# A change to a kernel

A Trainium2 kernel in raw Bass. Each change is traced through the code before it is run; then its result is given, and at the end why.

## The inputs

From the reference program:

~~~python
kernel_name = 'mk_adj_ffn_d1_adj_r2_6334aa'
_drawn_inputs = setup_inputs
def setup_inputs(seed: int=0):
    np.random.seed(seed)
    _w = jnp.asarray
    def _rec_inputs():
        import jax
        import jax.numpy as jnp
        _gk = jax.random.key(seed)
        x = -0.0002422 + 1 * jax.random.normal(jax.random.fold_in(_gk, 1), (32, 256, 512), jnp.float32)
        _w = (1.0 + jnp.arange(256, dtype=jnp.float32)) ** (-0.5)
        _w = _w / _w.mean()
        _pij = jnp.clip(0.03125 * _w[:, None] * _w[None, :], 0.0, 1.0)
        _a = jax.random.uniform(jax.random.fold_in(_gk, 2), (32, 256, 256)) < _pij
        adj = _a.astype(jnp.int32)
        return (x, adj)
    x, adj = _rec_inputs()
    def _L0_gnn_setup():
        import jax, jax.numpy as jnp
        import numpy as np
        IN_DIM = 512
        OUT_DIM = 512
        BATCH = 128
        NUM_OBJS = 100
        key = jax.random.key(seed)
        k1, k2, k3, k4, k5 = jax.random.split(key, 5)
        stdv = 1.0 / np.sqrt(OUT_DIM)
        feature = jax.random.normal(k1, (BATCH, NUM_OBJS, IN_DIM), dtype=jnp.float32)
        graph = jax.random.randint(k2, (BATCH, NUM_OBJS, NUM_OBJS), 0, 2, dtype=jnp.int32)
        weight = jax.random.uniform(k3, (IN_DIM, OUT_DIM), dtype=jnp.float32, minval=-stdv, maxval=stdv)
        wq = jax.random.uniform(k4, (IN_DIM, OUT_DIM), dtype=jnp.float32, minval=-stdv, maxval=stdv)
        wk = jax.random.uniform(k5, (IN_DIM, OUT_DIM), dtype=jnp.float32, minval=-stdv, maxval=stdv)
        return {'feature': feature, 'graph': graph, 'weight': weight, 'wq': wq, 'wk': wk}
    _L0_gnn_all = _L0_gnn_setup()
    _L0_gnn_in = {k: v for k, v in _L0_gnn_all.items() if k in ('weight', 'wq', 'wk')}
    del _L0_gnn_all
    def _L0_ffn_setup():
        import jax, jax.numpy as jnp
        import numpy as np
        CAPACITY_FACTOR = 0.5
        NUM_HEADS = 16
        key = jax.random.key(seed)
        ks = jax.random.split(key, 6)
        B, N, D = (4, 2048, 512)
        s = 1.0 / np.sqrt(D)
        return {'token_inputs': jax.random.normal(ks[0], (B, N, D), jnp.float32), 'Wg': jax.random.normal(ks[1], (D, 1), jnp.float32) * s, 'Wq': jax.random.normal(ks[2], (D, D), jnp.float32) * s, 'Wk': jax.random.normal(ks[3], (D, D), jnp.float32) * s, 'Wv': jax.random.normal(ks[4], (D, D), jnp.float32) * s, 'Wo': jax.random.normal(ks[5], (D, D), jnp.float32) * s}
    _L0_ffn_all = _L0_ffn_setup()
    _L0_ffn_in = {k: v for k, v in _L0_ffn_all.items() if k in ('Wg', 'Wq', 'Wk', 'Wv', 'Wo')}
    del _L0_ffn_all
    return {'x': x, 'adj': adj, 'L0_gnn_weight': _L0_gnn_in['weight'], 'L0_gnn_wq': _L0_gnn_in['wq'], 'L0_gnn_wk': _L0_gnn_in['wk'], 'L0_ffn_Wg': _L0_ffn_in['Wg'], 'L0_ffn_Wq': _L0_ffn_in['Wq'], 'L0_ffn_Wk': _L0_ffn_in['Wk'], 'L0_ffn_Wv': _L0_ffn_in['Wv'], 'L0_ffn_Wo': _L0_ffn_in['Wo']}
def setup_inputs(seed=0):
    import zlib
    import numpy as np
    out = dict(_drawn_inputs(seed))
    spreads = {}
    factors = {}
    for name, (base, spread) in spreads.items():
        noise = np.random.default_rng([zlib.crc32(name.encode()), seed]).standard_normal(out[name].shape)
        drawn = base * np.exp(spread * noise) if base else spread * noise
        out[name] = jnp.asarray(drawn.astype(out[name].dtype))
    for name, factor in factors.items():
        out[name] = (out[name] * factor).astype(out[name].dtype)
    return out
~~~

## The kernel

This version passes the check below. Parts that the changes do not touch are left out, as marked.

~~~python
import math
from contextlib import ExitStack
import concourse.bass as bass
from concourse import mybir
def gnn_then_routed_attention(nc, x, adj_t, gnn_w, gnn_wq_t, gnn_wk_t, gate_w, wq, wk, wv, wo, out):
    fp32, fp16, i32 = mybir.dt.float32, mybir.dt.float16, mybir.dt.int32
    ALU, ACT, AX = mybir.AluOpType, mybir.ActivationFunctionType, mybir.AxisListType
    BATCHES, TOKENS, DIM = x.shape
    P = 128
    TC = TOKENS // P
    KC = DIM // P
    PICKED = TOKENS // 2
    HEADS = 16
    DH = DIM // HEADS
    GROUPS = P // DH
    EPS = 1e-5
    TINY = 2.0 ** -126
    FOLD = 2.0 ** -15
    assert PICKED == P and TC == 2 and KC == 4 and GROUPS == KC
    ctx = ExitStack()
    with ctx:
        def sb(name, shape, dt=fp32):
            return ctx.enter_context(nc.sbuf_tensor(name, shape, dt))
        def sem(name):
            return ctx.enter_context(nc.semaphore(name))
        def pair(name, shape):
            return [sb(f"{name}_hi", shape, fp16), sb(f"{name}_lo", shape, fp16)]
        NW = 7
        W_SLOTS = 5
# ... lines 30 to 36 left out
        w_pow = sb("w_pow", [P, NW])
        w_rec = sb("w_rec", [P, NW])
        w_scale = sb("w_scale", [P, NW])
        unscale = sb("unscale", [P, 8])
# ... lines 41 to 43 left out
        unscale_out = unscale[:, 6:7]
        gate_row = sb("gate_row", [P, DIM])
        ident = sb("ident", [P, P])
        ident16 = sb("ident16", [P, P], fp16)
        ones = sb("ones", [P, P])
        rank_row = sb("rank_row", [P, P])
        tie = sb("tie", [P, TC, TOKENS])
# ... lines 51 to 54 left out
        x_mid = [sb(f"x_mid{i}", [P, TC, DIM]) for i in range(2)]
# ... lines 56 to 70 left out
        y = pair("y", [P, TC, DIM])
        xn2 = sb("xn2", [P, TC, DIM])
        xn2_s = pair("xn2_s", [P, TC, DIM])
        z_junk = sb("z_junk", [P, TC, DIM])
        z = sb("z", [P, TC])
        z_exp = sb("z_exp", [P, TC])
        z_den = sb("z_den", [P, TC])
        gate = sb("gate", [P, TC])
        gate_out = [sb(f"gate_out{i}", [P, TC]) for i in range(2)]
        cmp_junk = sb("cmp_junk", [P, TC, TOKENS], fp16)
        rank = sb("rank", [P, TC])
        pick = sb("pick", [P, TC, PICKED], fp16)
        pick_t = sb("pick_t", [P, TOKENS], fp16)
        sel_t = pair("sel_t", [P, KC, PICKED])
        q_t = pair("q_t", [P, KC, PICKED])
        k_t = pair("k_t", [P, KC, PICKED])
# ... lines 87 to 94 left out
        o_sum = sb("o_sum", [P, HEADS, DH])
        o_norm = sb("o_norm", [P, HEADS, DH])
        o_t = pair("o_t", [P, KC, PICKED])
        proj = pair("proj", [P, DIM])
        banks = [ctx.enter_context(nc.psum_tensor(f"bank{i}", [P, DIM], fp32)) for i in range(8)]
        S, B = banks[:4], banks[4:]
        ps_xqk = [S[0], S[1]]
        ps_ot = S[2]
        ps_z = B[3]
        ps_pick_t = S[2][:, 0:TOKENS // 2].bitcast(fp16)
        ps_proj = S[3]
        ps_alpha = S[3]
        ps_scores = S
        ps_et = S
        ps_out = [B[0], B[1]]
        ps_sel = [B[2], B[3]]
        ps_q, ps_k, ps_v = B[2], B[3], B[0]
        ps_y = [B[1], B[2]]
# ... lines 113 to 116 left out
        consts_zeroed = sem("consts_zeroed")
        consts_ready = sem("consts_ready")
# ... lines 119 to 168 left out
        x_mid_ready = sem("x_mid_ready")
        z_ready = sem("z_ready")
        z_exp_ready = sem("z_exp_ready")
        z_den_ready = sem("z_den_ready")
        gate_ready = sem("gate_ready")
        gate_out_ready = sem("gate_out_ready")
        z_psum = sem("z_psum")
        rank_ready = sem("rank_ready")
        pick_ready = sem("pick_ready")
        sel_psum = sem("sel_psum")
        sel_hi_ready = sem("sel_hi_ready")
        sel_lo_ready = sem("sel_lo_ready")
        pick_psum = sem("pick_psum")
        pick_t_ready = sem("pick_t_ready")
        q_psum = sem("q_psum")
        q_hi_ready = sem("q_hi_ready")
        q_lo_ready = sem("q_lo_ready")
# ... lines 186 to 204 left out
        ot_hi_ready = sem("ot_hi_ready")
        ot_lo_ready = sem("ot_lo_ready")
        proj_psum = sem("proj_psum")
        proj_hi_ready = sem("proj_hi_ready")
        proj_lo_ready = sem("proj_lo_ready")
        out_psum = sem("out_psum")
        out_ready = sem("out_ready")
        gate_row_loaded = sem("gate_row_loaded")
        w_loaded = [sem(f"w{i}_loaded") for i in range(NW)]
        x_loaded = [sem(f"x_loaded{i}") for i in range(2)]
        adj_loaded = [sem(f"adj_loaded{i}") for i in range(2)]
        out_stored = [sem(f"out_stored{i}") for i in range(2)]
        WGROUPS = [(0, 2), (2, 3), (3, 6), (6, NW)]
        x_view = x.rearrange("b (c p) d -> b p c d", p=P)
        adj_view = adj_t.rearrange("b (c p) n -> b p c n", p=P)
        out_view = out.rearrange("b (c p) d -> b p c d", p=P)
        def periods(engine, period):
            period(0, 0, 0, gnn=True, attn=False, tail=False, nxt=True)
            period(1, 0, 1, gnn=True, attn=True, tail=False, nxt=True)
            with engine.Fori(1, BATCHES // 2 - 1) as half:
                period(half * 2, half, 0, gnn=True, attn=True, tail=True, nxt=True)
                period(half * 2 + 1, half, 1, gnn=True, attn=True, tail=True, nxt=True)
            end = BATCHES // 2
            period(BATCHES - 2, end - 1, 0, gnn=True, attn=True, tail=True, nxt=True)
            period(BATCHES - 1, end - 1, 1, gnn=True, attn=True, tail=True, nxt=False)
            period(BATCHES, end, 0, gnn=False, attn=True, tail=True, nxt=False)
            period(BATCHES + 1, end, 1, gnn=False, attn=False, tail=True, nxt=False)
        def first(t):
            return isinstance(t, int) and t == 0
        def second(t):
            return isinstance(t, int) and t == 1
        def slot(half, par, back):
            return (par - back) % 2, half + (par - back) // 2
        block = ctx.enter_context(nc.Block())
        @block.sync
        def _(sp):
            def load_x(b, buf):
                sp.dma_start(x_in[buf][:, :, :], x_view[b]).then_inc(x_loaded[buf], 16)
            def load_adj(b, buf):
                sp.dma_start(adj_in[buf][:, :, :], adj_view[b]).then_inc(adj_loaded[buf], 16)
            def load_w(i, w):
                sp.dma_start(w_raw[:, i % W_SLOTS, :].rearrange("p (k n) -> p k n", k=KC),
                             w.rearrange("(k p) n -> p k n", p=P)).then_inc(w_loaded[i], 16)
            load_w(0, gnn_wq_t)
            load_w(1, gnn_wk_t)
            load_x(0, 0)
            load_adj(0, 0)
            load_w(2, gnn_w)
            load_x(1, 1)
            load_adj(1, 1)
            sp.dma_start(gate_row[:, :], gate_w.partition_broadcast(P)).then_inc(gate_row_loaded, 16)
            for i, w in ((3, wq), (4, wk), (5, wv), (6, wo)):
                if i >= W_SLOTS:
                    sp.wait_ge(w_lo_ready, i - W_SLOTS + 1)
                load_w(i, w)
            def period(t, half, par, gnn, attn, tail, nxt):
                if nxt and attn:
                    sp.wait_ge(x_mid_ready, (t - 1) * TC + TC)
                    load_x(t + 1, slot(half, par, -1)[0])
                if tail:
                    sp.wait_ge(out_ready, (t - 2) * TC + TC)
                    buf = slot(half, par, 2)[0]
                    sp.dma_start(out_view[t - 2], x_mid[buf][:, :, :]).then_inc(out_stored[buf], 16)
                if gnn and not (isinstance(t, int) and t + 2 >= BATCHES):
                    sp.wait_ge(al_masked_ready, t + 1)
                    load_adj(t + 2, slot(half, par, -2)[0])
            periods(sp, period)
            for buf in range(2):
                sp.wait_ge(out_stored[buf], 16 * (BATCHES // 2))
        @block.gpsimd
        def _(pool):
            pool.memset(half_neg[:, :], -0.5).then_inc(consts_zeroed, 1)
            pool.memset(eps[:, :], EPS).then_inc(consts_zeroed, 1)
            pool.memset(ident[:, :], 0.0).then_inc(consts_zeroed, 1)
            pool.memset(ident16[:, :], 0.0).then_inc(consts_zeroed, 1)
            pool.memset(tie[:, :, :], 0.0).then_inc(consts_zeroed, 1)
            pool.wait_ge(consts_zeroed, 5)
            for m in (ident, ident16):
                pool.affine_select(out=m[:, :], in_=m[:, :], compare_op=ALU.not_equal, fill=1.0, base=0,
                                   pattern=[[-1, P]], channel_multiplier=1).then_inc(consts_ready, 1)
            pool.memset(ones[:, :], 1.0).then_inc(consts_ready, 1)
            pool.iota(rank_row[:, :], pattern=[[1, P]], base=0, channel_multiplier=0,
                      allow_small_or_imprecise_dtypes=True).then_inc(consts_ready, 1)
            pool.affine_select(out=tie[:, :, :], in_=tie[:, :, :], compare_op=ALU.is_ge, fill=-TINY, base=0,
                               pattern=[[-P, TC], [1, TOKENS]], channel_multiplier=-1)\
                .then_inc(consts_ready, 1)
            def inverse_std(n, b, moments_ready, var_ready, rstd_ready):
                pool.wait_ge(moments_ready, b * TC + TC)
                pool.tensor_tensor(var_eps[n][:, :], moments[n][:, :, 1], eps[:, :], ALU.add)\
                    .then_inc(var_ready, 1)
                pool.wait_ge(var_ready, b + 1)
                pool.tensor_tensor(rstd[n][:, :], var_eps[n][:, :], half_neg[:, :], ALU.pow)\
                    .then_inc(rstd_ready, 1)
            def weight_low(i):
                pool.wait_ge(w_hi_ready, min(i + 1, NW))
                pool.tensor_tensor(w_split[i][1][:, :, :].rearrange("p k n -> p (k n)"), w_raw[:, i % W_SLOTS, :],
                                   w_split[i][0][:, :, :].rearrange("p k n -> p (k n)"), ALU.subtract)\
                    .then_inc(w_low_by_pool, 1)
            inverse_std(0, 0, moments1_ready, var1_ready, rstd1_ready)
            weight_low(2)
            def period(t, half, par, gnn, attn, tail, nxt):
                if tail:
                    for i in range(2):
                        pool.wait_ge(o_sum_ready, (t - 2) * 2 + i + 1)
                        pool.tensor_tensor(
                            o_norm[:, 8 * i:8 * i + 8, :], o_sum[:, 8 * i:8 * i + 8, :],
                            o_rec[:, 8 * i:8 * i + 8].unsqueeze(2).to_broadcast([P, 8, DH]),
                            ALU.mult).then_inc(o_norm_ready, 1)
                if attn:
                    inverse_std(1, t - 1, moments2_ready, var2_ready, rstd2_ready)
                    for c in range(TC):
                        pool.wait_ge(xn2_hi_ready, (t - 1) * TC + c + 1)
                        pool.tensor_tensor(xn2_s[1][:, c, :], xn2[:, c, :], xn2_s[0][:, c, :], ALU.subtract)\
                            .then_inc(xn2_lo_ready, 1)
                if second(t):
                    weight_low(4)
                if nxt:
                    inverse_std(0, t + 1, moments1_ready, var1_ready, rstd1_ready)
                if second(t):
                    weight_low(5)
                    pool.wait_ge(w_hi_ready, NW)
                    pool.tensor_scalar(w_raw[:, 6 % W_SLOTS, :], w_raw[:, 6 % W_SLOTS, :], w_scale[:, 6:7], None,
                                       ALU.mult).then_inc(w_scaled_by_pool, 1)
                    pool.wait_ge(w_scaled_by_pool, 1)
                    weight_low(6)
            periods(pool, period)
        @block.scalar
        def _(act):
            def high(dst, src, psum_sem, count, done, scale=1.0):
                act.wait_ge(psum_sem, count)
                act.activation(dst, src, ACT.Copy, scale=scale).then_inc(done, 1)
            def weight_high(i, k0, k1):
                act.activation(w_split[i][0][:, k0:k1, :].rearrange("p k n -> p (k n)"),
                               w_raw[:, i % W_SLOTS, k0 * DIM:k1 * DIM],
                               ACT.Copy, scale=w_scale[:, i:i + 1]).then_inc(w_hi_ready, 1)
            def scale_weight(i, g):
                act.wait_ge(w_scale_ready, g + 1)
                act.activation(w_raw[:, i % W_SLOTS, :], w_raw[:, i % W_SLOTS, :], ACT.Copy,
                               scale=w_scale[:, i:i + 1]).then_inc(w_scaled_ready, 1)
            def scaled_weight_high(i):
                act.wait_ge(w_scaled_ready, max(1, i - 2))
                act.activation(w_split[i][0][:, :, :].rearrange("p k n -> p (k n)"), w_raw[:, i % W_SLOTS, :],
                               ACT.Copy).then_inc(w_hi_ready, 1)
            def gnn_qk_high(k):
                high(gnn_qk[0][:, k, :], S[k][:, :], qk_psum, k + 1, qk_hi_ready, scale=FOLD)
# ... lines 350 to 360 left out
            def period(t, half, par, gnn, attn, tail, nxt):
# ... lines 362 to 369 left out
                def xqk_high(i):
                    high(xqk_t[0][:, 2 * i:2 * i + 2, :].rearrange("p k n -> p (k n)"), ps_xqk[i][:, :],
                         xqk_psum, g * 2 + i + 1, xqk_hi_ready)
                if gnn:
                    xqk_high(0)
                if second(t):
                    act.wait_ge(w_scale_ready, 3)
                    weight_high(3, 0, KC)
                    xqk_high(1)
                if attn:
                    for c in range(TC):
                        act.wait_ge(xn2_ready, a * TC + c + 1)
                        act.activation(xn2_s[0][:, c, :], xn2[:, c, :], ACT.Copy).then_inc(xn2_hi_ready, 1)
                    act.wait_ge(z_ready, a * TC + TC)
                    act.activation(z_exp[:, :], z[:, :], ACT.Exp, scale=-1.0).then_inc(z_exp_ready, 1)
                if second(t):
                    scale_weight(4, 2)
                    scaled_weight_high(4)
                if tail:
                    high(proj[0][:, :], ps_proj[:, :], proj_psum, f + 1, proj_hi_ready, scale=FOLD)
                if gnn and not second(t):
                    xqk_high(1)
                if attn:
                    if tail:
                        act.wait_ge(out_psum, f * TC + TC)
                    high(pick_t[:, :], ps_pick_t, pick_psum, a + 1, pick_t_ready)
                    high(sel_t[0][:, :, :].rearrange("p k n -> p (k n)"), ps_sel[0][:, :],
                         sel_psum, a * 2 + 1, sel_hi_ready)
                if second(t):
# ... lines 399 to 403 left out
                def xt_high():
                    for i in range(2):
                        high(xn_t[1 - par][0][:, 2 * i:2 * i + 2, :].rearrange("p k n -> p (k n)"), ps_xt[i][:, :],
                             xt_psum, (g + 1) * 2 + i + 1, xt_hi_ready)
# ... lines 408 to 414 left out
                def exponentials(i):
                    act.wait_ge(s_bias_ready, a * GROUPS + i + 1)
                    for j in range(KC):
                        h = 4 * i + j
                        head = GROUPS * j + i
                        last = act.activation(e[:, i, j, :], ps_scores[i][:, j * P:j * P + P], ACT.Exp,
                                              bias=s_bias[:, h:h + 1], scale=unscale_scores,
                                              accum_out=e_sum[:, head:head + 1])
                    last.then_inc(e_ready, 1)
# ... lines 424 to 441 left out
        def _(dve):
            def low(dst, src, hi, hi_sem, count, done, scale=None):
                dve.wait_ge(hi_sem, count)
                if scale is None:
                    ins = dve.tensor_tensor(dst, src, hi, ALU.subtract)
                else:
                    ins = dve.scalar_tensor_tensor(out=dst, in0=src, scalar=scale, in1=hi,
                                                   op0=ALU.mult, op1=ALU.subtract)
                ins.then_inc(done, 1)
            def weight_maximum(i):
                dve.wait_ge(w_loaded[i], 16)
                dve.tensor_reduce(w_max[:, i:i + 1], w_raw[:, i % W_SLOTS, :], AX.X, ALU.max,
                                  apply_absolute_value=True).then_inc(w_max_ready, 1)
            def weight_tops(g):
                lo, up = WGROUPS[g]
                n = up - lo
                dve.wait_ge(w_top_psum, g + 1)
                dve.tensor_reduce(w_top[0:n, g:g + 1], ps_bound[g][0:n, 0:P], AX.X, ALU.max)\
                    .then_inc(w_top_ready, 1)
                dve.wait_ge(w_top_ready, g + 1)
                dve.tensor_scalar(w_diag[0:n, g, 0:n], ident[0:n, 0:n], w_top[0:n, g:g + 1], None, ALU.mult)\
                    .then_inc(w_diag_ready, 1)
            def weight_scales(g):
                lo, up = WGROUPS[g]
                n = up - lo
                dve.wait_ge(w_bound_psum, g + 1)
                dve.tensor_scalar(w_bound[:, lo:up], ps_bound[g][:, P:P + n], 1e-30, None, ALU.max)\
                    .then_inc(w_bound_ready, 1)
                dve.wait_ge(w_bound_ready, g + 1)
                dve.tensor_scalar(w_pow[:, lo:up].bitcast(i32), w_bound[:, lo:up].bitcast(i32), 0x7F800000, None,
                                  ALU.bitwise_and).then_inc(w_pow_ready, 1)
                dve.wait_ge(w_pow_ready, g + 1)
                dve.reciprocal(w_rec[:, lo:up], w_pow[:, lo:up]).then_inc(w_rec_ready, 1)
                dve.wait_ge(w_rec_ready, g + 1)
                dve.tensor_scalar(w_scale[:, lo:up], w_rec[:, lo:up], 32.0, None, ALU.mult)\
                    .then_inc(w_scale_ready, 1)
            def weight_low(i, hi_sem, count, k0=0, k1=KC):
                low(w_split[i][1][:, k0:k1, :].rearrange("p k n -> p (k n)"),
                    w_raw[:, i % W_SLOTS, k0 * DIM:k1 * DIM],
                    w_split[i][0][:, k0:k1, :].rearrange("p k n -> p (k n)"), hi_sem, count, w_lo_ready,
                    scale=w_scale[:, i:i + 1])
            def gnn_qk_low(k):
                low(gnn_qk[1][:, k, :], S[k][:, :], gnn_qk[0][:, k, :], qk_hi_ready, k + 1, qk_lo_ready, scale=FOLD)
            def statistics_of(n, c, src, stats_ready):
                dve.bn_stats(stats[n][:, c, :], src[:, c, :]).then_inc(stats_ready, 1)
            def moments_of(n, moments_ready):
                dve.drain()
                for c in range(TC):
                    dve.bn_aggr(moments[n][:, c, :], stats[n][:, c, :]).then_inc(moments_ready, 1)
            def normalise(n, dst, src, b, rstd_ready, done):
                dve.wait_ge(rstd_ready, b + 1)
                for c in range(TC):
                    dve.tensor_scalar(dst[:, c, :], src[:, c, :], moments[n][:, c, 0:1], rstd[n][:, c:c + 1],
                                      ALU.subtract, ALU.mult).then_inc(done, 1)
            def xt_low(b, buf):
                for i in range(2):
                    low(xn_t[buf][1][:, 2 * i:2 * i + 2, :].rearrange("p k n -> p (k n)"), ps_xt[i][:, :],
                        xn_t[buf][0][:, 2 * i:2 * i + 2, :].rearrange("p k n -> p (k n)"),
                        xt_hi_ready, b * 2 + i + 1, xt_lo_ready)
# ... lines 501 to 529 left out
            def period(t, half, par, gnn, attn, tail, nxt):
# ... lines 531 to 553 left out
                if second(t):
                    weight_scales(2)
                    dve.scalar_tensor_tensor(out=unscale[:, 4:5], in0=w_pow[:, 3:4],
                                             scalar=1.0 / (1024.0 * math.sqrt(DH)), in1=w_pow[:, 4:5],
                                             op0=ALU.mult, op1=ALU.mult).then_inc(unscale_ready, 1)
                if attn:
                    normalise(1, xn2, x_mid[buf_a], a, rstd2_ready, xn2_ready)
                    for c in range(TC):
                        dve.wait_ge(xn2_ready, a * TC + c + 1)
                        dve.scalar_tensor_tensor(out=z_junk[:, c, :], in0=xn2[:, c, :], scalar=1.0,
                                                 in1=gate_row[:, :], op0=ALU.mult, op1=ALU.mult,
                                                 accum_out=z[:, c:c + 1]).then_inc(z_ready, 1)
                if tail:
                    low(o_t[1][:, :, :].rearrange("p k n -> p (k n)"), ps_ot[:, :],
                        o_t[0][:, :, :].rearrange("p k n -> p (k n)"), ot_hi_ready, f + 1, ot_lo_ready)
                def xqk_low(i):
                    low(xqk_t[1][:, 2 * i:2 * i + 2, :].rearrange("p k n -> p (k n)"), ps_xqk[i][:, :],
                        xqk_t[0][:, 2 * i:2 * i + 2, :].rearrange("p k n -> p (k n)"),
                        xqk_hi_ready, g * 2 + i + 1, xqk_lo_ready)
# ... lines 573 to 576 left out
                if attn:
                    dve.wait_ge(z_psum, a + 1)
                    for c in range(TC):
                        dve.scalar_tensor_tensor(out=cmp_junk[:, c, :], in0=ps_z[:, 0:TOKENS], scalar=z[:, c:c + 1],
                                                 in1=tie[:, c, :], op0=ALU.subtract, op1=ALU.is_gt,
                                                 accum_out=rank[:, c:c + 1]).then_inc(rank_ready, 1)
                    for c in range(TC):
                        dve.wait_ge(rank_ready, a * TC + c + 1)
                        dve.tensor_scalar(pick[:, c, :], rank_row[:, :], rank[:, c:c + 1], None, ALU.is_equal)\
                            .then_inc(pick_ready, 1)
                if tail:
                    low(proj[1][:, :], ps_proj[:, :], proj[0][:, :], proj_hi_ready, f + 1, proj_lo_ready, scale=FOLD)
                if gnn and not second(t):
                    xqk_low(1)
                if attn:
                    dve.wait_ge(z_exp_ready, a + 1)
                    dve.tensor_scalar(z_den[:, :], z_exp[:, :], 1.0, None, ALU.add).then_inc(z_den_ready, 1)
                    if second(t):
                        weight_low(3, w_hi_ready, 4)
# ... lines 596 to 598 left out
                    dve.wait_ge(z_den_ready, a + 1)
                    dve.reciprocal(gate[:, :], z_den[:, :]).then_inc(gate_ready, 1)
                def output_gate():
                    dve.wait_ge(gate_ready, a + 1)
                    dve.tensor_scalar(gate_out[buf_a][:, :], gate[:, :], unscale_out, None, ALU.mult)\
                        .then_inc(gate_out_ready, 1)
                if attn and not second(t):
                    output_gate()
                if tail:
                    for c in range(TC):
                        dve.wait_ge(out_psum, f * TC + c + 1)
                        dve.scalar_tensor_tensor(out=x_mid[buf_f][:, c, :], in0=ps_out[c][:, :],
                                                 scalar=gate_out[buf_f][:, c:c + 1], in1=x_mid[buf_f][:, c, :],
                                                 op0=ALU.mult, op1=ALU.add).then_inc(out_ready, 1)
                if nxt:
                    buf_n, half_n = slot(half, par, -1)
                    dve.wait_ge(x_loaded[buf_n], half_n * 16 + 16)
# ... lines 616 to 648 left out
                    xt_low(g + 1, 1 - par)
                if second(t):
                    weight_scales(3)
                    dve.scalar_tensor_tensor(out=unscale[:, 6:7], in0=w_pow[:, 5:6], scalar=1.0 / (1024.0 * FOLD),
                                             in1=w_pow[:, 6:7], op0=ALU.mult, op1=ALU.mult).then_inc(unscale_ready, 1)
                    dve.wait_ge(unscale_ready, 4)
                    output_gate()
# ... lines 656 to 664 left out
                def split_y0():
                    dve.wait_ge(y_psum, g * TC + 1)
                    dve.tensor_copy(y[0][:, 0, :], ps_y[0][:, :]).then_inc(y0_hi_ready, 1)
                    low(y[1][:, 0, :], ps_y[0][:, :], y[0][:, 0, :], y0_hi_ready, g + 1, y_lo_ready)
# ... lines 669 to 705 left out
        def _(pe):
            PASSES = ((0, 0), (0, 1), (1, 0))
            def product(dst, steps, lhs, rhs, passes=range(3)):
                for n in passes:
                    l, r = PASSES[n]
                    for k in range(steps):
                        last = pe.matmul(dst, lhs(l, k), rhs(r, k), start=(n == 0 and k == 0),
                                         stop=(n == 2 and k == steps - 1))
                return last
            def weight_rows(g):
                lo, up = WGROUPS[g]
                pe.transpose(ps_bound[g][0:up - lo, 0:P], w_max[:, lo:up], ident[:, :]).then_inc(w_top_psum, 1)
            def weight_bounds(g):
                lo, up = WGROUPS[g]
                n = up - lo
                pe.wait_ge(w_diag_ready, g + 1)
                pe.matmul(ps_bound[g][:, P:P + n], ones[0:n, :], w_diag[0:n, g, 0:n], start=True, stop=True)\
                    .then_inc(w_bound_psum, 1)
            def transpose_x(b):
                pe.wait_ge(xn_ready, b * TC + TC)
                for i in range(2):
                    for k in (2 * i, 2 * i + 1):
                        for c in range(TC):
                            at = (k % 2) * TOKENS + c * P
                            last = pe.transpose(ps_xt[i][:, at:at + P], xn[:, c, k * P:k * P + P], ident[:, :])
                    last.then_inc(xt_psum, 1)
# ... lines 732 to 735 left out
            def gnn_qk_product(k, passes):
                return product(S[k][:, :], KC, lambda p, o: w_split[0][p][:, o, k * P:k * P + P],
                               lambda p, o: w_split[1][p][:, o, :], passes)
# ... lines 739 to 755 left out
            def head_scores(tiles, groups):
                for j in tiles:
                    for n, (l, r) in enumerate(PASSES):
                        for i in groups:
                            rows = slice(i * DH, i * DH + DH)
                            last = pe.matmul(ps_scores[i][:, j * P:j * P + P], q_t[l][rows, j, :], k_t[r][rows, j, :],
                                             start=(n == 0), stop=(n == 2))
                return last
            def project(passes):
                return product(ps_proj[:, :], KC, lambda p, k: o_t[p][:, k, :],
                               lambda p, k: w_split[6][p][:, k, :], passes)
            def period(t, half, par, gnn, attn, tail, nxt):
                g, a, f = t, t - 1, t - 2
                x_t = xn_t[par]
                def xqk(j, passes=range(3)):
                    return product(ps_xqk[j // 2][:, (j % 2) * TOKENS:(j % 2 + 1) * TOKENS], KC,
                                   lambda p, k: gnn_qk[p][:, k, j * P:j * P + P], lambda p, k: x_t[p][:, k, :],
                                   passes)
                def scores_t(m):
                    return product(ps_alpha[:, m * TOKENS:(m + 1) * TOKENS], KC,
                                   lambda p, k: x_t[p][:, k, m * P:m * P + P], lambda p, k: xqk_t[p][:, k, :])
# ... lines 777 to 803 left out
                if attn:
                    pe.wait_ge(z_ready, a * TC + TC)
                    for c in range(TC):
                        last = pe.transpose(ps_z[:, c * P:c * P + P], z[:, c:c + 1].to_broadcast([P, P]), ident[:, :])
                    last.then_inc(z_psum, 1)
                if gnn and not second(t):
                    xqk(3, range(1))
                if tail:
                    pe.wait_ge(ot_lo_ready, f + 1)
                    project((2,)).then_inc(proj_psum, 1)
                if gnn and not second(t):
                    xqk(3, range(1, 3)).then_inc(xqk_psum, 1)
# ... lines 816 to 818 left out
                def pick_part(p):
                    for k in range(KC):
                        for c in range(TC):
                            last = pe.matmul(ps_sel[p][:, k * P:k * P + P], xn2_s[p][:, c, k * P:k * P + P],
                                             pick[:, c, :], start=(c == 0), stop=(c == TC - 1))
                    last.then_inc(sel_psum, 1)
                if attn:
                    pe.wait_ge(pick_ready, a * TC + TC)
                    for c in range(TC):
                        last = pe.transpose(ps_pick_t[:, c * P:c * P + P], pick[:, c, :], ident16[:, :])
                    last.then_inc(pick_psum, 1)
                    pe.wait_ge(xn2_hi_ready, a * TC + TC)
                    pick_part(0)
                    pe.wait_ge(xn2_lo_ready, a * TC + TC)
                    pick_part(1)
                if tail:
                    pe.wait_ge(proj_lo_ready, f + 1)
                    for c in range(TC):
                        for p in range(2):
                            last = pe.matmul(ps_out[c][:, :], pick_t[:, c * P:c * P + P], proj[p][:, :],
                                             start=(p == 0), stop=(p == 1))
                        last.then_inc(out_psum, 1)
                if gnn and not second(t):
                    pe.wait_ge(xqk_lo_ready, g * 2 + 2)
                    scores_t(0)
                if second(t):
                    scores_t(1).then_inc(alpha_psum, 1)
                if attn:
                    pe.wait_ge(sel_hi_ready, a + 1)
                    pe.wait_ge(sel_lo_ready, a + 1)
                    for w, ps, done in ((3, ps_q, q_psum), (4, ps_k, k_psum)):
# ... lines 850 to 853 left out
                        for j in range(KC):
                            last = product(ps[:, j * P:j * P + P], KC, lambda p, k: w_split[w][p][:, k, j * P:j * P + P],
                                           lambda p, k: sel_t[p][:, k, :])
                        last.then_inc(done, 1)
                if gnn and not second(t):
                    scores_t(1).then_inc(alpha_psum, 1)
                if nxt and not first(t):
                    if tail:
                        pe.wait_ge(out_ready, f * TC + TC)
                    transpose_x(g + 1)
                if attn:
                    pe.wait_ge(q_lo_ready, a + 1)
                    pe.wait_ge(k_lo_ready, a + 1)
                    pe.wait_ge(pick_t_ready, a + 1)
                    if second(t):
                        pe.wait_ge(w_max_ready, NW)
                        weight_rows(3)
# ... lines 871 to 874 left out
                    last = head_scores(range(2, KC), range(GROUPS))
                    last.then_inc(scores_psum, 1)
                    if second(t):
                        weight_bounds(3)
                    if nxt:
                        pe.wait_ge(xt_lo_ready, (g + 1) * 2 + 1)
                    elif tail:
                        pe.wait_ge(out_ready, f * TC + TC)
                    if second(t):
                        pe.wait_ge(w_low_by_pool, 3)
                    product(ps_v[:, :], KC, lambda p, k: sel_t[p][:, k, :], lambda p, k: w_split[5][p][:, k, :])\
# ... lines 886 to 930 left out
_NAMES = ["x", "adj_t", "gnn_w", "gnn_wq_t", "gnn_wk_t", "gate_w", "wq", "wk", "wv", "wo"]
def kernel(x, adj, L0_gnn_weight, L0_gnn_wq, L0_gnn_wk, L0_ffn_Wg, L0_ffn_Wq, L0_ffn_Wk, L0_ffn_Wv, L0_ffn_Wo):
# ... lines 933 to 943 left out
    for name, a in zip(_NAMES, given):
        a = _np.ascontiguousarray(a)
        arrays[f"in_{name}"] = a
        args.append(nc.dram_tensor(f"in_{name}", a.shape, _mybir.dt.from_np(a.dtype), kind="ExternalInput").ap())
    args.append(nc.dram_tensor("out_0", given[0].shape, _mybir.dt.float32, kind="ExternalOutput").ap())
# ... lines 949 to 952 left out
~~~

## The check

Each version is built for the chip and then run in the instruction-level simulator with its race detector on. The run must end, and the outputs must be finite and agree with the reference within bounds. A version can fail by a data race, a semaphore race, a deadlock, NaN or inf, wrong values, a read of memory that it has not written, or a refusal by the build. The simulator fills memory that was never written with NaN and refuses most reads of bytes that still belong to an earlier tile.

## Change 1, to the kernel above

~~~diff
--- before.py
+++ after.py
@@ -44,7 +44,6 @@
         unscale_out = unscale[:, 6:7]
         gate_row = sb("gate_row", [P, DIM])
         ident = sb("ident", [P, P])
-        ident16 = sb("ident16", [P, P], fp16)
         ones = sb("ones", [P, P])
         rank_row = sb("rank_row", [P, P])
         tie = sb("tie", [P, TC, TOKENS])
@@ -71,16 +70,20 @@
         y = pair("y", [P, TC, DIM])
         xn2 = sb("xn2", [P, TC, DIM])
         xn2_s = pair("xn2_s", [P, TC, DIM])
-        z_junk = sb("z_junk", [P, TC, DIM])
-        z = sb("z", [P, TC])
-        z_exp = sb("z_exp", [P, TC])
-        z_den = sb("z_den", [P, TC])
-        gate = sb("gate", [P, TC])
-        gate_out = [sb(f"gate_out{i}", [P, TC]) for i in range(2)]
+        z_junk = sb("z_junk", [P, TC, DIM], fp16)
+        z_id = sb("z_id", [P, TC, 2])
+        z_exp = sb("z_exp", [P, 1])
+        z_den = sb("z_den", [P, 1])
+        gate = sb("gate", [P, 1])
+        gate_out = [sb(f"gate_out{i}", [P, 1]) for i in range(2)]
+        picked_id = [sb(f"picked_id{i}", [P, 1], i32) for i in range(2)]
+        first_row = sb("first_row", [P, 1], i32)
+        batch_rows = sb("batch_rows", [P, 1], i32)
+        picked_row = [sb(f"picked_row{i}", [P, 1], i32) for i in range(2)]
         cmp_junk = sb("cmp_junk", [P, TC, TOKENS], fp16)
         rank = sb("rank", [P, TC])
         pick = sb("pick", [P, TC, PICKED], fp16)
-        pick_t = sb("pick_t", [P, TOKENS], fp16)
+        pick32 = sb("pick32", [P, TC, PICKED])
         sel_t = pair("sel_t", [P, KC, PICKED])
         q_t = pair("q_t", [P, KC, PICKED])
         k_t = pair("k_t", [P, KC, PICKED])
@@ -95,18 +98,17 @@
         o_sum = sb("o_sum", [P, HEADS, DH])
         o_norm = sb("o_norm", [P, HEADS, DH])
         o_t = pair("o_t", [P, KC, PICKED])
-        proj = pair("proj", [P, DIM])
+        gated = [sb(f"gated{i}", [P, DIM]) for i in range(2)]
         banks = [ctx.enter_context(nc.psum_tensor(f"bank{i}", [P, DIM], fp32)) for i in range(8)]
         S, B = banks[:4], banks[4:]
         ps_xqk = [S[0], S[1]]
         ps_ot = S[2]
         ps_z = B[3]
-        ps_pick_t = S[2][:, 0:TOKENS // 2].bitcast(fp16)
+        ps_picked = S[2][:, 0:2]
         ps_proj = S[3]
         ps_alpha = S[3]
         ps_scores = S
         ps_et = S
-        ps_out = [B[0], B[1]]
         ps_sel = [B[2], B[3]]
         ps_q, ps_k, ps_v = B[2], B[3], B[0]
         ps_y = [B[1], B[2]]
@@ -172,14 +174,17 @@
         z_den_ready = sem("z_den_ready")
         gate_ready = sem("gate_ready")
         gate_out_ready = sem("gate_out_ready")
+        picked_psum = sem("picked_psum")
+        picked_id_ready = sem("picked_id_ready")
+        pick32_ready = sem("pick32_ready")
+        picked_row_ready = sem("picked_row_ready")
+        gated_ready = sem("gated_ready")
         z_psum = sem("z_psum")
         rank_ready = sem("rank_ready")
         pick_ready = sem("pick_ready")
         sel_psum = sem("sel_psum")
         sel_hi_ready = sem("sel_hi_ready")
         sel_lo_ready = sem("sel_lo_ready")
-        pick_psum = sem("pick_psum")
-        pick_t_ready = sem("pick_t_ready")
         q_psum = sem("q_psum")
         q_hi_ready = sem("q_hi_ready")
         q_lo_ready = sem("q_lo_ready")
@@ -205,19 +210,17 @@
         ot_hi_ready = sem("ot_hi_ready")
         ot_lo_ready = sem("ot_lo_ready")
         proj_psum = sem("proj_psum")
-        proj_hi_ready = sem("proj_hi_ready")
-        proj_lo_ready = sem("proj_lo_ready")
-        out_psum = sem("out_psum")
-        out_ready = sem("out_ready")
         gate_row_loaded = sem("gate_row_loaded")
         w_loaded = [sem(f"w{i}_loaded") for i in range(NW)]
         x_loaded = [sem(f"x_loaded{i}") for i in range(2)]
         adj_loaded = [sem(f"adj_loaded{i}") for i in range(2)]
         out_stored = [sem(f"out_stored{i}") for i in range(2)]
+        gated_added = [sem(f"gated_added{i}") for i in range(2)]
         WGROUPS = [(0, 2), (2, 3), (3, 6), (6, NW)]
         x_view = x.rearrange("b (c p) d -> b p c d", p=P)
         adj_view = adj_t.rearrange("b (c p) n -> b p c n", p=P)
         out_view = out.rearrange("b (c p) d -> b p c d", p=P)
+        out_rows = out.rearrange("b n d -> (b n) d")
         def periods(engine, period):
             period(0, 0, 0, gnn=True, attn=False, tail=False, nxt=True)
             period(1, 0, 1, gnn=True, attn=True, tail=False, nxt=True)
@@ -261,33 +264,36 @@
                 if nxt and attn:
                     sp.wait_ge(x_mid_ready, (t - 1) * TC + TC)
                     load_x(t + 1, slot(half, par, -1)[0])
-                if tail:
-                    sp.wait_ge(out_ready, (t - 2) * TC + TC)
-                    buf = slot(half, par, 2)[0]
-                    sp.dma_start(out_view[t - 2], x_mid[buf][:, :, :]).then_inc(out_stored[buf], 16)
+                if attn:
+                    sp.wait_ge(x_mid_ready, (t - 1) * TC + TC)
+                    buf = slot(half, par, 1)[0]
+                    sp.dma_start(out_view[t - 1], x_mid[buf][:, :, :]).then_inc(out_stored[buf], 16)
                 if gnn and not (isinstance(t, int) and t + 2 >= BATCHES):
                     sp.wait_ge(al_masked_ready, t + 1)
                     load_adj(t + 2, slot(half, par, -2)[0])
             periods(sp, period)
             for buf in range(2):
                 sp.wait_ge(out_stored[buf], 16 * (BATCHES // 2))
+                sp.wait_ge(gated_added[buf], 16 * (BATCHES // 2))
         @block.gpsimd
         def _(pool):
             pool.memset(half_neg[:, :], -0.5).then_inc(consts_zeroed, 1)
             pool.memset(eps[:, :], EPS).then_inc(consts_zeroed, 1)
             pool.memset(ident[:, :], 0.0).then_inc(consts_zeroed, 1)
-            pool.memset(ident16[:, :], 0.0).then_inc(consts_zeroed, 1)
             pool.memset(tie[:, :, :], 0.0).then_inc(consts_zeroed, 1)
-            pool.wait_ge(consts_zeroed, 5)
-            for m in (ident, ident16):
-                pool.affine_select(out=m[:, :], in_=m[:, :], compare_op=ALU.not_equal, fill=1.0, base=0,
-                                   pattern=[[-1, P]], channel_multiplier=1).then_inc(consts_ready, 1)
+            pool.memset(first_row[:, :], 0).then_inc(consts_zeroed, 1)
+            pool.memset(batch_rows[:, :], TOKENS).then_inc(consts_zeroed, 1)
+            pool.wait_ge(consts_zeroed, 6)
+            pool.affine_select(out=ident[:, :], in_=ident[:, :], compare_op=ALU.not_equal, fill=1.0, base=0,
+                               pattern=[[-1, P]], channel_multiplier=1).then_inc(consts_ready, 1)
             pool.memset(ones[:, :], 1.0).then_inc(consts_ready, 1)
             pool.iota(rank_row[:, :], pattern=[[1, P]], base=0, channel_multiplier=0,
                       allow_small_or_imprecise_dtypes=True).then_inc(consts_ready, 1)
             pool.affine_select(out=tie[:, :, :], in_=tie[:, :, :], compare_op=ALU.is_ge, fill=-TINY, base=0,
                                pattern=[[-P, TC], [1, TOKENS]], channel_multiplier=-1)\
                 .then_inc(consts_ready, 1)
+            pool.iota(z_id[:, :, 1], pattern=[[P, TC]], base=0, channel_multiplier=1,
+                      allow_small_or_imprecise_dtypes=True).then_inc(consts_ready, 1)
             def inverse_std(n, b, moments_ready, var_ready, rstd_ready):
                 pool.wait_ge(moments_ready, b * TC + TC)
                 pool.tensor_tensor(var_eps[n][:, :], moments[n][:, :, 1], eps[:, :], ALU.add)\
@@ -318,6 +324,20 @@
                             .then_inc(xn2_lo_ready, 1)
                 if second(t):
                     weight_low(4)
+                if tail:
+                    buf, before = slot(half, par, 2)
+                    if not (isinstance(t, int) and t < 4):
+                        pool.wait_ge(gated_added[buf], before * 16)
+                    pool.wait_ge(gated_ready, t - 2 + 1)
+                    pool.wait_ge(out_stored[buf], before * 16 + 16)
+                    pool.tensor_tensor(picked_row[buf][:, :], picked_id[buf][:, :], first_row[:, :], ALU.add)\
+                        .then_inc(picked_row_ready, 1)
+                    pool.drain()
+                    pool.indirect_dma_start(out_rows, bass.IndirectOffsetOnAxis(
+                        ap=picked_row[buf][:, :].bitcast(mybir.dt.uint32), axis=0), gated[buf][:, :], None,
+                        compute_op=ALU.add).then_inc(gated_added[buf], 16)
+                    pool.tensor_tensor(first_row[:, :], first_row[:, :], batch_rows[:, :], ALU.add)\
+                        .then_inc(picked_row_ready, 1)
                 if nxt:
                     inverse_std(0, t + 1, moments1_ready, var1_ready, rstd1_ready)
                 if second(t):
@@ -380,19 +400,21 @@
                     for c in range(TC):
                         act.wait_ge(xn2_ready, a * TC + c + 1)
                         act.activation(xn2_s[0][:, c, :], xn2[:, c, :], ACT.Copy).then_inc(xn2_hi_ready, 1)
-                    act.wait_ge(z_ready, a * TC + TC)
-                    act.activation(z_exp[:, :], z[:, :], ACT.Exp, scale=-1.0).then_inc(z_exp_ready, 1)
                 if second(t):
                     scale_weight(4, 2)
                     scaled_weight_high(4)
                 if tail:
-                    high(proj[0][:, :], ps_proj[:, :], proj_psum, f + 1, proj_hi_ready, scale=FOLD)
+                    buf_f, half_f = slot(half, par, 2)
+                    act.wait_ge(proj_psum, f + 1)
+                    if not (isinstance(t, int) and t < 4):
+                        act.wait_ge(gated_added[buf_f], half_f * 16)
+                    act.activation(gated[buf_f][:, :], ps_proj[:, :], ACT.Copy, scale=gate_out[buf_f][:, 0:1])\
+                        .then_inc(gated_ready, 1)
                 if gnn and not second(t):
                     xqk_high(1)
                 if attn:
-                    if tail:
-                        act.wait_ge(out_psum, f * TC + TC)
-                    high(pick_t[:, :], ps_pick_t, pick_psum, a + 1, pick_t_ready)
+                    act.wait_ge(picked_psum, a + 1)
+                    act.activation(z_exp[:, :], ps_picked[:, 0:1], ACT.Exp, scale=-1.0).then_inc(z_exp_ready, 1)
                     high(sel_t[0][:, :, :].rearrange("p k n -> p (k n)"), ps_sel[0][:, :],
                          sel_psum, a * 2 + 1, sel_hi_ready)
                 if second(t):
@@ -562,7 +584,7 @@
                         dve.wait_ge(xn2_ready, a * TC + c + 1)
                         dve.scalar_tensor_tensor(out=z_junk[:, c, :], in0=xn2[:, c, :], scalar=1.0,
                                                  in1=gate_row[:, :], op0=ALU.mult, op1=ALU.mult,
-                                                 accum_out=z[:, c:c + 1]).then_inc(z_ready, 1)
+                                                 accum_out=z_id[:, c, 0:1]).then_inc(z_ready, 1)
                 if tail:
                     low(o_t[1][:, :, :].rearrange("p k n -> p (k n)"), ps_ot[:, :],
                         o_t[0][:, :, :].rearrange("p k n -> p (k n)"), ot_hi_ready, f + 1, ot_lo_ready)
@@ -577,18 +599,21 @@
                 if attn:
                     dve.wait_ge(z_psum, a + 1)
                     for c in range(TC):
-                        dve.scalar_tensor_tensor(out=cmp_junk[:, c, :], in0=ps_z[:, 0:TOKENS], scalar=z[:, c:c + 1],
+                        dve.scalar_tensor_tensor(out=cmp_junk[:, c, :], in0=ps_z[:, 0:TOKENS], scalar=z_id[:, c, 0:1],
                                                  in1=tie[:, c, :], op0=ALU.subtract, op1=ALU.is_gt,
                                                  accum_out=rank[:, c:c + 1]).then_inc(rank_ready, 1)
                     for c in range(TC):
                         dve.wait_ge(rank_ready, a * TC + c + 1)
                         dve.tensor_scalar(pick[:, c, :], rank_row[:, :], rank[:, c:c + 1], None, ALU.is_equal)\
                             .then_inc(pick_ready, 1)
-                if tail:
-                    low(proj[1][:, :], ps_proj[:, :], proj[0][:, :], proj_hi_ready, f + 1, proj_lo_ready, scale=FOLD)
+                        dve.tensor_scalar(pick32[:, c, :], rank_row[:, :], rank[:, c:c + 1], None, ALU.is_equal)\
+                            .then_inc(pick32_ready, 1)
                 if gnn and not second(t):
                     xqk_low(1)
                 if attn:
+                    dve.wait_ge(picked_psum, a + 1)
+                    dve.tensor_scalar(picked_id[buf_a][:, :], ps_picked[:, 1:2], float(TOKENS - 1), None, ALU.min)\
+                        .then_inc(picked_id_ready, 1)
                     dve.wait_ge(z_exp_ready, a + 1)
                     dve.tensor_scalar(z_den[:, :], z_exp[:, :], 1.0, None, ALU.add).then_inc(z_den_ready, 1)
                     if second(t):
@@ -604,12 +629,6 @@
                         .then_inc(gate_out_ready, 1)
                 if attn and not second(t):
                     output_gate()
-                if tail:
-                    for c in range(TC):
-                        dve.wait_ge(out_psum, f * TC + c + 1)
-                        dve.scalar_tensor_tensor(out=x_mid[buf_f][:, c, :], in0=ps_out[c][:, :],
-                                                 scalar=gate_out[buf_f][:, c:c + 1], in1=x_mid[buf_f][:, c, :],
-                                                 op0=ALU.mult, op1=ALU.add).then_inc(out_ready, 1)
                 if nxt:
                     buf_n, half_n = slot(half, par, -1)
                     dve.wait_ge(x_loaded[buf_n], half_n * 16 + 16)
@@ -649,7 +668,7 @@
                     xt_low(g + 1, 1 - par)
                 if second(t):
                     weight_scales(3)
-                    dve.scalar_tensor_tensor(out=unscale[:, 6:7], in0=w_pow[:, 5:6], scalar=1.0 / (1024.0 * FOLD),
+                    dve.scalar_tensor_tensor(out=unscale[:, 6:7], in0=w_pow[:, 5:6], scalar=1.0 / 1024.0,
                                              in1=w_pow[:, 6:7], op0=ALU.mult, op1=ALU.mult).then_inc(unscale_ready, 1)
                     dve.wait_ge(unscale_ready, 4)
                     output_gate()
@@ -804,7 +823,7 @@
                 if attn:
                     pe.wait_ge(z_ready, a * TC + TC)
                     for c in range(TC):
-                        last = pe.transpose(ps_z[:, c * P:c * P + P], z[:, c:c + 1].to_broadcast([P, P]), ident[:, :])
+                        last = pe.transpose(ps_z[:, c * P:c * P + P], z_id[:, c, 0:1].to_broadcast([P, P]), ident[:, :])
                     last.then_inc(z_psum, 1)
                 if gnn and not second(t):
                     xqk(3, range(1))
@@ -824,20 +843,17 @@
                     last.then_inc(sel_psum, 1)
                 if attn:
                     pe.wait_ge(pick_ready, a * TC + TC)
-                    for c in range(TC):
-                        last = pe.transpose(ps_pick_t[:, c * P:c * P + P], pick[:, c, :], ident16[:, :])
-                    last.then_inc(pick_psum, 1)
+                    pe.wait_ge(pick32_ready, a * TC + TC)
+                    for c in range(TC):
+                        last = pe.matmul(ps_picked, pick32[:, c, :], z_id[:, c, :], start=(c == 0),
+                                         stop=(c == TC - 1))
+                    last.then_inc(picked_psum, 1)
                     pe.wait_ge(xn2_hi_ready, a * TC + TC)
                     pick_part(0)
                     pe.wait_ge(xn2_lo_ready, a * TC + TC)
                     pick_part(1)
                 if tail:
-                    pe.wait_ge(proj_lo_ready, f + 1)
-                    for c in range(TC):
-                        for p in range(2):
-                            last = pe.matmul(ps_out[c][:, :], pick_t[:, c * P:c * P + P], proj[p][:, :],
-                                             start=(p == 0), stop=(p == 1))
-                        last.then_inc(out_psum, 1)
+                    pe.wait_ge(gated_ready, f + 1)
                 if gnn and not second(t):
                     pe.wait_ge(xqk_lo_ready, g * 2 + 2)
                     scores_t(0)
@@ -858,13 +874,12 @@
                 if gnn and not second(t):
                     scores_t(1).then_inc(alpha_psum, 1)
                 if nxt and not first(t):
-                    if tail:
-                        pe.wait_ge(out_ready, f * TC + TC)
                     transpose_x(g + 1)
                 if attn:
                     pe.wait_ge(q_lo_ready, a + 1)
                     pe.wait_ge(k_lo_ready, a + 1)
-                    pe.wait_ge(pick_t_ready, a + 1)
+                    pe.wait_ge(z_exp_ready, a + 1)
+                    pe.wait_ge(picked_id_ready, a + 1)
                     if second(t):
                         pe.wait_ge(w_max_ready, NW)
                         weight_rows(3)
@@ -878,8 +893,6 @@
                         weight_bounds(3)
                     if nxt:
                         pe.wait_ge(xt_lo_ready, (g + 1) * 2 + 1)
-                    elif tail:
-                        pe.wait_ge(out_ready, f * TC + TC)
                     if second(t):
                         pe.wait_ge(w_low_by_pool, 3)
                     product(ps_v[:, :], KC, lambda p, k: sel_t[p][:, k, :], lambda p, k: w_split[5][p][:, k, :])\
~~~

### Trace

1. Hunks in diff order.
- SBUF: `ident16`, `pick_t`, `proj` go; `z` becomes `z_id` [P,2,2]; `z_exp`, `z_den`, `gate`, `gate_out` shrink to [P,1]; new `picked_id`, `first_row`, `batch_rows`, `picked_row` (i32), `pick32`, `gated`; `z_junk` becomes fp16.
- PSUM: `ps_picked = S[2][:, 0:2]` replaces `ps_pick_t`; `ps_out` (B[0], B[1]) goes.
- Semaphores: five new plus `gated_added[2]`; six removed; view `out_rows`.
- Sync: `x_mid` stored one period earlier; final wait on `gated_added`.
- Pool constants: six memsets, an iota into `z_id[:, :, 1]`.
- Pool tail: int add, drain, accumulating indirect scatter into `out_rows`, `first_row` update.
- ACT: tail writes `gated` from `ps_proj`; exp reads `ps_picked[:, 0:1]`.
- DVE: `z_id` accumulator, `pick32`, `picked_id` from `ps_picked[:, 1:2]`; `proj` low and residual add removed; unscale constant loses FOLD.
- PE: matmul into `ps_picked`; output matmuls replaced by a `gated_ready` wait; `out_ready` waits removed; two new waits before the scores.

2. Constant counts. `consts_zeroed`: half_neg, eps, ident, tie, first_row, batch_rows give 6, matching `pool.wait_ge(consts_zeroed, 6)`. `consts_ready` increments before: ident, ident16, ones, rank_row, tie, total 5. After: ident, ones, rank_row, tie, the `z_id` iota, total 5. A wait for 5 still covers everything, the new iota included. The waits themselves are left out.

3. Who reads bank S[2] after the new matmul? PE does `pe.matmul(ps_picked, pick32[:, c, :], z_id[:, c, :], ...)` for c = 0, 1, then `last.then_inc(picked_psum, 1)`. Two engines wait on that one count.
- ACT: `act.wait_ge(picked_psum, a + 1)`, then `act.activation(z_exp[:, :], ps_picked[:, 0:1], ACT.Exp, ...)`.
- DVE: `dve.wait_ge(picked_psum, a + 1)`, then `dve.tensor_scalar(picked_id[buf_a][:, :], ps_picked[:, 1:2], ...)`.

Both operands span 128 partitions of S[2], at bytes 0 to 3 and 4 to 7, so all four quadrants of one bank.

4. Does DVE's read follow ACT's? The next DVE line, `dve.wait_ge(z_exp_ready, a + 1)`, stands after the `picked_id` instruction and only holds back `z_den` and what follows it. The waits in front of the read are `z_psum`, `rank_ready` and, for t other than 1 and 32, `xqk_hi_ready` at `g * 2 + 2` through `xqk_low(1)`. ACT raises that count in `xqk_high(1)`, which comes before its exp. Lines 573 to 576 are left out, but they precede the `pick32` writes, on which the matmul and hence the exp depend, so they cannot wait on this exp. DVE's read is not behind ACT's.

5. Does ACT's read follow DVE's? `picked_id_ready` is awaited only in `pe.wait_ge(picked_id_ready, a + 1)`. ACT's printed waits before the exp are `xn2_ready`, `proj_psum`, `gated_added`, `xqk_psum`, `picked_psum`, and at t = 1 `w_scale_ready` at 3. DVE gives that last count in `weight_scales(2)`, ahead of `normalise`, far before the `picked_id` line. No edge runs this way either.

6. Trips. t = 1, a = 0: both engines wait for `picked_psum` >= 1. t = 16, a = 15: both wait for 16. t = 32, a = 31: both wait for 32, and with `gnn=False` DVE goes straight from `pick32` to that wait. In each period one increment releases both reads together. The Trainium skill, "PSUM — Partial Sum Buffer", states that two engines on one bank and quadrant at once collide, a ScalarE read against a VectorE read included, even on disjoint columns. The removed code had only ACT's `high(pick_t...)` reading this region. The pair is unordered on every schedule, first at t = 1.

7. Is S[2] free for the matmul? `ps_ot` is the same bank. PE waits `ot_lo_ready` at `f + 1` before `project((2,))`, and that DVE low itself waits on `ot_hi_ready`, so both readers of `ps_ot` are done. The later `head_scores` writes to S sit behind `z_exp_ready` and `picked_id_ready` at `a + 1`. Both sides close.

8. `ps_proj` and `ps_alpha` share S[3]. ACT's `gated` copy is now the only reader; `pe.wait_ge(gated_ready, f + 1)` precedes `scores_t(0)`. For t = 2 it needs 1, given by the first tail copy. No conflict remains there.

9. `gated[buf]` reuse. t = 2: slot(1,0,2) gives buf 0, before 0, wait skipped. t = 4: slot(2,0,2) gives buf 0, before 1, wait for 16, the scatter of t = 2. t = 33: slot(16,1,2) gives buf 1, before 15, wait for 240. Inside `Fori` with half = 1, t = 2 is a register and the wait is for 0, harmless. Sixteen scatters per buffer give 256, equal to `16 * (BATCHES // 2)`.

10. Store against scatter. Batch 0 is stored at t = 1: slot(0,1,1) gives buf 0, count 16. Pool at t = 2 waits `out_stored[0]` >= 0*16+16. Batch 31 is stored at t = 32 in buf 1, the sixteenth store, 256; pool at t = 33 waits 15*16+16 = 256. The accumulate follows the plain write. The wait that guards rewriting `x_mid` is in left-out lines.

11. `picked_id[buf]`. Is DVE's write ordered before pool's read? DVE writes at period a+1; PE waits `picked_id_ready` there; PE's next-period `proj_psum` releases ACT's copy, whose `gated_ready` pool awaits. That chain holds. The rewrite comes one period after pool's read: it needs `pick_part`'s predecessor waits, and PE in period t+1 waits on DVE work fed by `rstd2_ready` of t+1, which pool issues after the `pool.drain()` of period t. Ordered.

12. `first_row`. Pool updates it after the drain and reads it in the next tail. Between them `inverse_std` waits on `var_ready` of a later instruction; in period 33 neither `attn` nor `nxt` holds, and after the update at t = 32 only `o_sum_ready`, `gated_*` and `out_stored` waits intervene. `picked_row_ready` is never awaited. A same-engine read-after-write finding is possible late, at t = 33.

13. `gate_out[buf_f]` read by ACT with no `gate_out_ready` wait. The order rests on DVE's later increments reaching PE and then `proj_psum`; the deciding lines are partly left out.

14. Removed `out_ready` waits guarded B[0] and B[1] against DVE's reads of `ps_out`; those reads are gone. For `ps_v` in B[0] at t = 32 no `ps_xt` reader is pending in printed lines.

15. Legality and values. The fp32 matmul has M = 128, N = 2. Accumulating indirect DMA is issued from GpSimd, as the Trainium skill, "DMA: Bandwidth & Descriptors", requires; indices are unique when ranks are. Dropping FOLD from both the `proj` split and `unscale[:, 6:7]` leaves the product unchanged. Whether the builder takes `compute_op` with a uint32 offset view, the Trainium skill does not say.

16. Weighing. No build refusal follows from the printed lines. The first certain fault is the unordered ACT and DVE reads of bank S[2] at t = 1, present on every schedule. The `first_row` and `gate_out` orderings are only possible faults and come later. The forecast is a PSUM bank conflict reported as a data race.

Verdict before the run: it fails with a data race (chance of passing: 14 in 100).

### Result

The version failed with a data race.

~~~text
PsumBankConflict: PSUM bank conflict (core 0): Activation READ(bank2) and the earlier DVE READ(bank2) both use PSUM bank 2, partitions 0-31, and nothing orders them: the earlier instruction is DVE instruction #84 and engine Activation is only synchronized with DVE instructions through #83.
Prior Instruction I-1005 : DVE TensorScalarPtr wait:S[picked_psum]>=1 out=[dt.int32@picked_id0_set:[[1, 128], [1, 1]]] in=[dt.float32@bank2_set+1:[[512, 128], [1, 1]], 255] op0=AluOpType.min reverse0=False op1=AluOpType.bypass reverse1=False apply_transpose=False is_tensor_scalar_addr=False is_scalar_tensor_tensor=False is_tensor_tensor_scan=False negate_second_output=False  update:S[picked_id_ready]++1
Current Instruction I-426 : ACT Activation wait:S[picked_psum]>=1 out=[dt.float32@z_exp_set:[[1, 128], [1, 1]]] in=[dt.float32@bank2_set:[[512, 128], [1, 1]], 0, -1, 0] func=ActivationFunctionType.Exp  update:S[z_exp_ready]++1
~~~

## Trying a fix

Steps 3 to 6 found this. The message's earlier reader, DVE #84, is the `picked_id` TensorScalarPtr; the current one is Activation's `z_exp` read. Both use bank 2, and Activation is ordered only through DVE #83. Moving DVE's read behind its existing `z_exp_ready` wait supplies the edge.

~~~diff
--- before.py
+++ after.py
@@ -613,7 +613,7 @@
                 if attn:
                     dve.wait_ge(picked_psum, a + 1)
+                    dve.wait_ge(z_exp_ready, a + 1)
                     dve.tensor_scalar(picked_id[buf_a][:, :], ps_picked[:, 1:2], float(TOKENS - 1), None, ALU.min)\
                         .then_inc(picked_id_ready, 1)
-                    dve.wait_ge(z_exp_ready, a + 1)
                     dve.tensor_scalar(z_den[:, :], z_exp[:, :], 1.0, None, ALU.add).then_inc(z_den_ready, 1)
                     if second(t):
~~~

In every period `z_exp_ready` at `a + 1` now orders Activation's bank 2 read before DVE's. Its exp needs `picked_psum`, never `picked_id_ready`, so the move closes no cycle; PE still waits for both readers before the scores, and no count or space changes. The remaining risk is a hidden fault in the accumulating scatter, such as its builder arguments or its overlap with stores of other batches to `out`. A pass is likelier than not. Chance of passing: 72 in 100.

The patched version passed the check.

The pass confirms that the two bank 2 reads are now ordered and that the accumulating scatter builds and clears the check; the patched version was not run on a chip. The patch cures the fault with one order edge. It gives up only the overlap of the two reads, which the bank forbids. PE's `z_exp_ready` wait before the scores is now implied by `picked_id_ready` and could go. The printed lines show no other place to mend.

## Why change 1 failed

The rule is the one that step 6 quotes from "PSUM — Partial Sum Buffer": two engines may not use one bank and quadrant at once, reads included, even on disjoint columns. In the original kernel the region `ps_pick_t` had one printed reader, ACT's `high(pick_t...)`.

A chip would be harmed when the reads overlap: the same page reports a `PSUM_COLLISION` error and wrong data for colliding readers, here a scatter index or a gate.

The trace in hindsight. Steps 3 to 6 decided it. Step 11 holds: `picked_id` of batch a is written in period a+1, read in a+2 and its buffer rewritten in a+3, one period after pool's read. Step 9 is false in "wait skipped": t = 2 runs inside `Fori`, where t is no int, so the wait is issued, for 0, as the end of that step says; the tail periods with an int t are 30 to 33, so the skip never applies. The lists of waits in steps 4 and 5 are incomplete: they leave out DVE's `rstd2_ready`, `xn2_ready` and `ot_hi_ready` and, at t = 1, the waits inside DVE's `weight_scales(2)` and ACT's wait on its own `w_scaled_ready`; none of these orders the pair. The second suspicion, `first_row` at t = 33 in step 12, stands unchanged in the patched version and was not reported. It is likely ordered: pool's `o_norm` instructions of t = 33 follow the update, and `gated_ready` at 32 likely depends on them through left-out lines. The doubts of steps 13 and 15 (`gate_out`, the uint32 offset view) also passed. Steps 2, 10, 13 and 14 rested on left-out lines; step 8's "only reader" covers printed lines only.

To carry over. When a change lets two engines access one PSUM bank and quadrant, two readers included, check that one access is ordered after the other's completion, directly or through a chain of waits: a shared wait on the matmul's semaphore releases both together, and disjoint columns of one bank and quadrant do not separate them.
